# A change to a kernel

A Trainium2 kernel in Tile. Each change is traced through the code before it is run; then its result is given, and at the end why.

## The inputs

From the reference program:

~~~python
kernel_name = 'mk_adj_resnorm_d2_adj_1024_38a92d'
def setup_inputs(seed: int = 0):
    np.random.seed(seed)
    _w = jnp.asarray
    def _rec_inputs():
        import jax
        import jax.numpy as jnp
        _gk = jax.random.key(seed)
        x = -0.0003929 + 0.9999 * jax.random.normal(jax.random.fold_in(_gk, 1), (32, 512, 1024), jnp.float32)
        _w = (1.0 + jnp.arange(512, dtype=jnp.float32)) ** -0.5
        _w = _w / _w.mean()
        _pij = jnp.clip(0.0625 * _w[:, None] * _w[None, :], 0.0, 1.0)
        _a = jax.random.uniform(jax.random.fold_in(_gk, 2), (512, 512)) < _pij
        _a = jnp.logical_or(_a, jnp.swapaxes(_a, -1, -2))
        _a = jnp.logical_or(_a, jnp.eye(512, dtype=bool))
        _af = _a.astype(jnp.float32)
        _af = _af * jax.random.uniform(jax.random.fold_in(_gk, 3), (512, 512), jnp.float32, 0.05, 0.198159)
        adj = _af
        return x, adj
    x, adj = _rec_inputs()
    def _L0_gnn_setup():
        import jax, jax.numpy as jnp
        import numpy as np
        NEG_SLOPE = 0.01
        key = jax.random.key(seed)
        k1, k2, k3, k4, k5 = jax.random.split(key, 5)
        B, C, N, O = (32, 512, 1024, 512)
        x = jax.random.normal(k1, (B, C, N), dtype=jnp.float32)
        wq = jax.random.normal(k2, (C,), dtype=jnp.float32) * (1.0 / np.sqrt(C))
        wk = jax.random.normal(k3, (C,), dtype=jnp.float32) * (1.0 / np.sqrt(C))
        wm = jax.random.normal(k4, (O, C), dtype=jnp.float32) * (1.0 / np.sqrt(C))
        bm = jax.random.normal(k5, (O,), dtype=jnp.float32) * 0.01
        return {'x': x, 'wq': wq, 'wk': wk, 'wm': wm, 'bm': bm}
    _L0_gnn_all = _L0_gnn_setup()
    _L0_gnn_in = {k: v for k, v in _L0_gnn_all.items() if k in ('wq', 'wk', 'bm', )}
    del _L0_gnn_all
    def _L1_gnn_setup():
        import jax, jax.numpy as jnp
        import numpy as np
        DIM = 199
        K_HOP = 3
        def _khop_support(n, k):
            A = np.eye(n, dtype=np.float64)
            idx = np.arange(n)
            A[idx, (idx + 1) % n] = 1.0
            A[(idx + 1) % n, idx] = 1.0
            S = np.linalg.matrix_power(A, k)
            return (S > 0).astype(np.float32)
        key = jax.random.key(seed)
        kx, kk = jax.random.split(key)
        batch, n, f = (256, DIM, 1024)
        x = jax.random.normal(kx, (batch, n, f), dtype=jnp.float32)
        support = jnp.asarray(_khop_support(n, K_HOP))
        limit = float(np.sqrt(6.0 / (n + n)))
        kernel = jax.random.uniform(kk, (n, n), minval=-limit, maxval=limit, dtype=jnp.float32)
        bias = jnp.zeros((f,), dtype=jnp.float32)
        return {'x': x, 'support': support, 'kernel': kernel, 'bias': bias}
    _L1_gnn_all = _L1_gnn_setup()
    _L1_gnn_in = {k: v for k, v in _L1_gnn_all.items() if k in ('bias', )}
    del _L1_gnn_all
    return {
        "x": x,
        "adj": adj,
        "L0_gnn_wq": _L0_gnn_in["wq"],
        "L0_gnn_wk": _L0_gnn_in["wk"],
        "L0_gnn_bm": _L0_gnn_in["bm"],
        "L1_gnn_bias": _L1_gnn_in["bias"],
    }
~~~

## The kernel

This version passes the check below.

~~~python
from contextlib import ExitStack
import concourse.bass as bass
import concourse.tile as tile
from concourse import mybir
from concourse.masks import make_identity
from concourse._compat import with_exitstack
F32 = mybir.dt.float32
BF16 = mybir.dt.bfloat16
I8 = mybir.dt.int8
U32 = mybir.dt.uint32
AF = mybir.ActivationFunctionType
ALU = mybir.AluOpType
AX = mybir.AxisListType
NEG_SLOPE = 0.01
EPS = 1e-5
TINY = 2.0**-126
FAR = -1e30
@with_exitstack
def gat_gcn_resnorm_kernel(
    ctx: ExitStack,
    tc: tile.TileContext,
    x: bass.AP,
    adj: bass.AP,
    wq: bass.AP,
    wk: bass.AP,
    bm: bass.AP,
    bias: bass.AP,
    out: bass.AP,
):
    nc = tc.nc
    P = 128
    B, C, N = x.shape
    CT = C // P
    NT = N // P
    H = 512
    NH = N // H
    CE = C // 2 + 1
    ZW = C + 2
    G = P // 2
    RH = 60
    R = 2 * RH
    NB = N // R + 1
    LAST = N - (NB - 1) * R
    TL = 48
    NS = 2 * ((NB - 1) * RH + TL)
    const = ctx.enter_context(tc.tile_pool(name="const", bufs=1))
    xpool = ctx.enter_context(tc.tile_pool(name="xpool", bufs=12))
    tpool = ctx.enter_context(tc.tile_pool(name="tpool", bufs=2))
    ypool = ctx.enter_context(tc.tile_pool(name="ypool", bufs=4))
    vpool = ctx.enter_context(tc.tile_pool(name="vpool", bufs=4))
    junk = ctx.enter_context(tc.tile_pool(name="junk", bufs=1))
    small = ctx.enter_context(tc.tile_pool(name="small", bufs=3))
    ps_mm = ctx.enter_context(tc.tile_pool(name="ps_mm", bufs=3, space=bass.MemoryType.PSUM))
    ps_t = ctx.enter_context(tc.tile_pool(name="ps_t", bufs=1, space=bass.MemoryType.PSUM))
    dram = ctx.enter_context(tc.tile_pool(name="dram", bufs=1, space=bass.MemoryType.DRAM))
    ident = const.tile([P, P], F32, name="ident")
    make_identity(nc, ident)
    mhalf = const.tile([P, 1], F32, name="mhalf")
    nc.vector.memset(mhalf, -0.5)
    adj_sb = const.tile([P, CT, C], F32, name="adj_sb")
    nc.sync.dma_start(out=adj_sb, in_=adj.rearrange("(r p) c -> p r c", p=P))
    wq_sb = const.tile([P, CT], F32, name="wq_sb")
    nc.scalar.dma_start(out=wq_sb, in_=wq.rearrange("(t p) -> p t", p=P))
    wk_sb = const.tile([P, CT], F32, name="wk_sb")
    nc.scalar.dma_start(out=wk_sb, in_=wk.rearrange("(t p) -> p t", p=P))
    bm_sb = const.tile([P, CT], F32, name="bm_sb")
    nc.scalar.dma_start(out=bm_sb, in_=bm.rearrange("(t p) -> p t", p=P))
    bias_bc = const.tile([P, N], F32, name="bias_bc")
    nc.scalar.dma_start(out=bias_bc, in_=bias.partition_broadcast(P))
    tri = const.tile([P, 2, G], F32, name="tri")
    nc.vector.memset(tri, 1.0)
    for half in range(2):
        p0 = half * G
        nc.gpsimd.affine_select(
            out=tri[p0 : p0 + G, 0, :], in_=tri[p0 : p0 + G, 0, :], pattern=[[-2, G]],
            compare_op=ALU.is_ge, fill=0.0, base=half * RH, channel_multiplier=1,
        )
        nc.gpsimd.affine_select(
            out=tri[p0 : p0 + G, 1, :], in_=tri[p0 : p0 + G, 1, :], pattern=[[2, G]],
            compare_op=ALU.is_ge, fill=0.0, base=-2 - half * RH, channel_multiplier=-1,
        )
    nc.vector.memset(tri[:, :, 0:1], 1.0)
    for row, i in ((0, 0), (G, 1)):
        nc.vector.memset(tri[row : row + 1, i, :], 1.0)
        nc.vector.memset(tri[row : row + 1, 1 - i, :], 0.0)
    el = const.tile([P, 2], F32, name="el")
    nc.vector.memset(el[:, 0:1], 1.0)
    nc.vector.memset(el[:, 1:2], NEG_SLOPE)
    nc.vector.memset(el[0:1, :], 0.0)
    nc.vector.memset(el[G : G + 1, :], 0.0)
    nel = const.tile([P, 2], F32, name="nel")
    nc.vector.tensor_scalar(nel, el, -1.0, None, ALU.mult)
    first = const.tile([P, 2 * N - P], BF16, name="first")
    nc.vector.memset(first, TINY)
    nc.gpsimd.affine_select(
        out=first, in_=first, pattern=[[-1, 2 * N - P]], compare_op=ALU.is_ge,
        fill=0.0, base=N - P - 1, channel_multiplier=1,
    )
    zrow = const.tile([P, NT, ZW], F32, name="zrow")
    zs = const.tile([P, NB, ZW], F32, name="zs")
    nc.vector.memset(zs, 0.0)
    nc.vector.memset(zs[:, :, 0:1], FAR)
    nc.vector.memset(zs[:, :, C + 1 : ZW], 1.0)
    for row in (0, G):
        nc.vector.memset(zs[row : row + 1, :, C + 1 : ZW], 0.0)
    xs = {}
    def load(b, ct):
        xt = xpool.tile([P, N], F32, name=f"x_{b}_{ct}", tag="x")
        nc.sync.dma_start(out=xt, in_=x[b, ct * P : (ct + 1) * P, :])
        xs.setdefault(b, []).append(xt)
    for b in range(3):
        for ct in range(CT):
            load(b, ct)
    tdb = [dram.tile([3 * NS, ZW], F32, name=f"td{i}", tag=f"td{i}") for i in range(2)]
    for td in tdb:
        nc.sync.dma_start(
            out=td.rearrange("(s u) c -> s u c", u=3)[N:NS, 0, :], in_=zs[P + N - NS : P, 0, :]
        )
        odd = td.rearrange("(s w u) c -> s w (u c)", w=2, u=3)
        for r in range(0, NS // 2, P):
            n = min(P, NS // 2 - r)
            nc.sync.dma_start(
                out=odd[r : r + n, 1, ZW : 3 * ZW],
                in_=zs[0:n, 0:2, :].rearrange("p j c -> p (j c)"),
            )
    wmT = const.tile([P, CT, ZW], F32, name="wmT")
    for ct in range(CT):
        pt = ps_mm.tile([P, C], F32, name=f"pt_{ct}", tag="mm")
        for ot in range(CT):
            nc.tensor.transpose(
                pt[:, ot * P : (ot + 1) * P], adj_sb[:, ot, ct * P : (ct + 1) * P], ident
            )
        if ct % 2:
            nc.scalar.copy(wmT[:, ct, 1 : C + 1], pt)
        else:
            nc.vector.tensor_copy(wmT[:, ct, 1 : C + 1], pt)
    nc.vector.tensor_copy(wmT[:, :, 0], wq_sb)
    nc.vector.tensor_copy(wmT[:, :, C + 1], wk_sb)
    w1 = adj_sb
    nc.vector.tensor_tensor(w1, adj_sb, adj_sb, ALU.mult)
    for ct in range(CT):
        nc.vector.tensor_tensor(
            w1[:, ct, ct * P : (ct + 1) * P], w1[:, ct, ct * P : (ct + 1) * P], ident, ALU.add
        )
    lo, hi = slice(0, H), slice(H, N)
    nc.vector.tensor_tensor(bias_bc[:, hi], bias_bc[:, hi], bias_bc[:, lo], ALU.subtract)
    C2 = C // 2
    ws = const.tile([P, 3, CT // 2, C2], F32, name="ws")
    a11, a12 = w1[:, 0 : CT // 2, 0:C2], w1[:, CT // 2 : CT, 0:C2]
    a21, a22 = w1[:, 0 : CT // 2, C2:C], w1[:, CT // 2 : CT, C2:C]
    nc.vector.tensor_tensor(ws[:, 0], a21, a22, ALU.add)
    nc.vector.tensor_tensor(ws[:, 1], ws[:, 0], a11, ALU.subtract)
    nc.vector.tensor_tensor(ws[:, 2], a12, ws[:, 1], ALU.subtract)
    nc.vector.tensor_tensor(a21, a11, a21, ALU.subtract)
    quarters = {
        "A11": a11, "A12": a12, "A22": a22,
        "S1": ws[:, 0], "S2": ws[:, 1], "S3": a21, "S4": ws[:, 2],
    }
    lq = const.tile([P, 2 * NB * G], F32, name="lq")
    lw = lq.rearrange("p (k g) -> p k g", g=G)
    rows = const.tile([P, NT, 3 * ZW], F32, name="rows")
    room = {
        ("T1", 0): (5, 2), ("T2", 0): (5, 0), ("T2", 1): (5, 1),
        ("T1", 1): (6, 0), ("T3", 1): (6, 2), ("T3", 0): (6, 1),
        ("T4", 0): (7, 0), ("T4", 1): (7, 2),
    }
    info = {}
    ys = {}
    vs = {}
    ranks = {}
    due = {}
    us = {}
    ops = {}
    zps = {}
    tabs = {}
    tds = {}
    mixes = {}
    bws = {}
    qbs = {}
    tops = {}
    def project(b, nt, part):
        xb = xs[b]
        if part == 0:
            zps[b, nt] = ps_mm.tile([P, 2, H], F32, name=f"zp_{b}_{nt}", tag="mm")
        zp = zps[b, nt]
        for ct in range(part * CT // 2, (part + 1) * CT // 2):
            for h in range(2):
                nc.tensor.matmul(
                    zp[:, h, 0:CE],
                    xb[ct][:, nt * P : (nt + 1) * P],
                    wmT[:, ct, h * CE : (h + 1) * CE],
                    start=(ct == 0),
                    stop=(ct == CT - 1),
                )
        if part == 1:
            nc.scalar.copy(
                zrow[:, nt, :].rearrange("p (h c) -> p h c", h=2), zps.pop((b, nt))[:, :, 0:CE]
            )
    def peak(b):
        tops[b] = small.tile([P, 1], F32, name=f"q8_{b}", tag="q8")
        nc.vector.tensor_reduce(tops[b], zrow[:, :, 0], AX.X, ALU.max)
        kc = small.tile([P, NT], F32, name=f"kc_{b}", tag="kc")
        nc.vector.tensor_copy(kc, zrow[:, :, C + 1])
        nc.vector.memset(zrow[:, :, C + 1], 1.0)
        info[b] = kc
    def spread(b, to="lq"):
        pool, tag = (ps_mm, "mm") if to == "v" else (ps_t, "t")
        qb = pool.tile([P, N], F32, name=f"qb_{b}", tag=tag)
        for nt in range(NT):
            nc.tensor.transpose(
                qb[:, nt * P : (nt + 1) * P], zrow[:, nt, 0:1].to_broadcast([P, P]), ident
            )
        mx = ps_mm.tile([P, N], F32, name=f"mx_{b}", tag="mm")
        nc.tensor.transpose(mx[:, 0:P], tops.pop(b).to_broadcast([P, P]), ident)
        qmax = small.tile([P, 1], F32, name=f"qmax_{b}", tag="qmax")
        bw = small.tile([P, 2], F32, name=f"bw_{b}", tag="bw")
        nc.vector.tensor_reduce(qmax, mx[:, 0:P], AX.X, ALU.max)
        nc.vector.tensor_scalar(bw, nel, qmax, None, ALU.mult)
        if to == "v":
            qs = vpool.tile([P, N], F32, name=f"qs_{b}", tag="v")
            nc.scalar.copy(qs, qb)
            qb = qs
        else:
            qs = lq[:, 0:N]
            nc.scalar.copy(qs, qb)
        td = tdb[b % 2]
        rank = small.tile([P, NT], F32, name=f"rank_{b}", tag="rank")
        ranki = small.tile([P, NT], U32, name=f"ranki_{b}", tag="ranki")
        sgn = small.tile([P, NT], F32, name=f"sgn_{b}", tag="sgn")
        ranks[b] = (rank, ranki)
        tds[b] = td
        bws[b] = bw
        info[b] = (qs, info[b], sgn, qmax)
        qbs[b] = qb
    def place(b, nt):
        rank, ranki = ranks[b]
        qs = qbs[b]
        o = N - P - nt * P
        lt = junk.tile([P, N], I8, name=f"lt_{b}_{nt}", tag="lt")
        nc.vector.scalar_tensor_tensor(
            lt, qs, zrow[:, nt, 0:1], first[:, o : o + N],
            ALU.subtract, ALU.is_lt, accum_out=rank[:, nt : nt + 1],
        )
        nc.vector.tensor_scalar(ranki[:, nt : nt + 1], rank[:, nt : nt + 1], 3.0, None, ALU.mult)
    def send(b, nt):
        td, ranki = tds[b], ranks[b][1]
        sc = nc.gpsimd.indirect_dma_start(
            out=td[:, :],
            out_offset=bass.IndirectOffsetOnAxis(ap=ranki[:, nt : nt + 1], axis=0),
            in_=zrow[:, nt, :],
            in_offset=None,
            bounds_check=3 * N - 3,
            oob_is_err=False,
        )
        tc.declare_no_dep(sc.ins, group=f"sc_{b}", reason="ranks are distinct")
        tc.add_to_no_dep_group(f"sc_{b}", sc.ins)
    def order(b, nt):
        place(b, nt)
        send(b, nt)
    def count(b, nt):
        qs, kc, sgn, qmax = info[b]
        sg = junk.tile([P, N], I8, name=f"sg_{b}_{nt}", tag="sg")
        nc.scalar.activation(
            sg, qs, AF.Sign, bias=kc[:, nt : nt + 1], accum_out=sgn[:, nt : nt + 1]
        )
    def share(b):
        qs, kc, sgn, qmax = info[b]
        half = small.tile([P, NT], U32, name=f"half_{b}", tag="half")
        nc.vector.tensor_scalar(half, sgn, -0.25, 0.25 * N - 0.25, ALU.mult, ALU.add)
        idx = small.tile([P, NT], U32, name=f"idx_{b}", tag="idx")
        nc.vector.tensor_scalar(idx, half, 2.0, None, ALU.mult)
        t = small.tile([P, 2, NT], F32, name=f"tk_{b}", tag="tk")
        nc.vector.tensor_scalar(t[:, 0, :], kc, qmax, 0.0, ALU.add, ALU.min)
        nc.vector.tensor_scalar(t[:, 1, :], kc, qmax, 0.0, ALU.add, ALU.max)
        tl = small.tile([P, NT], F32, name=f"tl_{b}", tag="tl")
        nc.vector.scalar_tensor_tensor(tl, t[:, 0, :], NEG_SLOPE, t[:, 1, :], ALU.mult, ALU.add)
        ac = small.tile([P, NT, 3], F32, name=f"ac_{b}", tag="ac")
        nc.scalar.activation(ac[:, :, 1], t[:, 0, :], AF.Exp, scale=1.0 - NEG_SLOPE)
        nc.scalar.activation(ac[:, :, 2], t[:, 1, :], AF.Exp, scale=NEG_SLOPE - 1.0)
        info[b] = (idx, ac, kc, tl)
    def fetch(b):
        zd = tds[b].rearrange("(s u) c -> s u c", u=3)
        full = zd[0 : (NB - 1) * R, 0, :].rearrange("(j q p) c -> q p j c", q=2, p=RH)
        for half in range(2):
            r = (NB - 1) * R + half * RH
            n = min(RH, N - r)
            nc.sync.dma_start(
                out=zs[half * G + 1 : half * G + 1 + n, NB - 1, :], in_=zd[r : r + n, 0, :]
            )
        for j0, j1 in ((0, 2), (NB - 2, NB - 1), (2, NB - 2)):
            for half in range(2):
                nc.sync.dma_start(
                    out=zs[half * G + 1 : half * G + 1 + RH, j0:j1, :],
                    in_=full[half, :, j0:j1, :],
                )
    def weigh(b, part):
        bw = bws[b]
        if part == 0:
            w = small.tile([P, 2, NB], F32, name=f"w_{b}", tag="w")
            tabs[b] = w
        w = tabs[b]
        some = ((NB - 2, NB), (0, 2)) if part == 0 else ((0, NB - 2), (2, NB))
        for i, (j0, j1) in enumerate(some):
            nc.scalar.activation(
                w[:, i, j0:j1], zs[:, j0:j1, 0], AF.Exp,
                bias=bw[:, i : i + 1], scale=el[:, i : i + 1],
            )
        for i, (j0, j1) in enumerate(some):
            if part == 1:
                j0, j1 = max(j0, 1), min(j1, NB - 1)
            k = j0 - 1 if i == 0 else NB - 1 + j0
            nc.vector.tensor_tensor(
                lw[:, k : k + j1 - j0],
                tri[:, i, :].unsqueeze(1).to_broadcast([P, j1 - j0, G]),
                w[:, i, j0:j1].unsqueeze(2).to_broadcast([P, j1 - j0, G]),
                ALU.mult,
            )
        if part == 1:
            ends = w.rearrange("p i j -> p (i j)")[:, 0 : 2 * NB : 2 * NB - 1]
            nc.vector.tensor_tensor(
                lw[:, 2 * NB - 2 :], tri, ends.unsqueeze(2).to_broadcast([P, 2, G]), ALU.mult
            )
    def table(b, step, by=nc.gpsimd, pool=ps_t):
        td = tds[b].rearrange("(s w u) c -> s w u c", w=2, u=3)
        tp = pool.tile([P, 2, H], F32, name=f"tp_{b}_{step}", tag="t" if pool is ps_t else "mm")
        js = (NB - 1 - step, step)
        ks = (js[0] - 1 if js[0] else 2 * NB - 2, 2 * NB - 1 if js[1] == NB - 1 else NB - 1 + js[1])
        for h in range(2):
            for i, j in enumerate(js):
                nc.tensor.matmul(
                    tp[i * G : (i + 1) * G, h, 0:CE], lw[:, ks[i], :],
                    zs[:, j, h * CE : (h + 1) * CE], start=True, stop=True,
                )
        ts = tpool.tile([P, ZW], F32, name=f"ts_{b}_{step}", tag="ts")
        nc.scalar.copy(ts.rearrange("p (h c) -> p h c", h=2), tp[:, :, 0:CE])
        for i, j in enumerate(js):
            to = j - 1 + 2 * i
            if 0 <= to < NB and i == 0:
                by.tensor_copy(zs[0:1, to, 1:ZW], ts[0:1, 1:ZW])
            elif 0 <= to < NB:
                nc.scalar.copy(zs[G : G + 1, to, 1:ZW], ts[G : G + 1, 1:ZW])
        for i, j in enumerate(js):
            n = RH if j < NB - 1 else TL
            nc.sync.dma_start(
                out=td[j * RH : j * RH + n, 0, 1 + i, :], in_=ts[i * G + 1 : i * G + 1 + n, :]
            )
    def pick(b, mt):
        idx = info[b][0]
        nc.gpsimd.indirect_dma_start(
            out=rows[:, mt, :],
            out_offset=None,
            in_=tds[b].rearrange("(s u) c -> s (u c)", u=3),
            in_offset=bass.IndirectOffsetOnAxis(ap=idx[:, mt : mt + 1], axis=0),
            bounds_check=N,
            oob_is_err=False,
        )
    def own(b, k0=0, k1=NT):
        idx, ac, kc, tl = info[b]
        if k0 == 0:
            g = rows.rearrange("p k (u c) -> p k u c", u=3)
            ra = small.tile([P, NT, 3], F32, name=f"ra_{b}", tag="ra")
            mixes[b] = (g, ra)
        g, ra = mixes[b]
        n, ks = k1 - k0, slice(k0, k1)
        t = small.tile([P, NT], F32, name=f"s_{b}_{k0}", tag="s")[:, 0:n]
        nc.vector.tensor_tensor(t, g[:, ks, 0, 0], kc[:, ks], ALU.add)
        nc.vector.scalar_tensor_tensor(t, t, NEG_SLOPE, t, ALU.mult, ALU.max)
        nc.vector.tensor_tensor(t, t, tl[:, ks], ALU.subtract)
        nc.scalar.activation(ac[:, ks, 0], t, AF.Exp)
    def norm(b, k0=0, k1=NT):
        idx, ac, kc, tl = info[b]
        g, ra = mixes[b]
        n, ks = k1 - k0, slice(k0, k1)
        den = small.tile([P, NT], F32, name=f"den_{b}_{k0}", tag="den")[:, 0:n]
        nc.vector.tensor_tensor(ra[:, ks], g[:, ks, :, C + 1], ac[:, ks], ALU.mult)
        nc.vector.tensor_reduce(den, ra[:, ks], AX.X, ALU.add)
        nc.vector.reciprocal(den, den)
        nc.vector.tensor_tensor(
            ra[:, ks], ac[:, ks], den.unsqueeze(2).to_broadcast([P, n, 3]), ALU.mult
        )
    def shares(b, k0=0, k1=NT):
        own(b, k0, k1)
        norm(b, k0, k1)
    def scale(b, some):
        g, ra = mixes[b]
        for k in some:
            u = g[:, k, 1, 1 : C + 1]
            nc.scalar.activation(u, u, AF.Copy, scale=ra[:, k, 1:2])
    def gain(b, some):
        g, ra = mixes[b]
        for k in some:
            u = g[:, k, 1, 1 : C + 1]
            for i in (2, 0):
                nc.vector.scalar_tensor_tensor(
                    u, g[:, k, i, 1 : C + 1], ra[:, k, i : i + 1], u, ALU.mult, ALU.add
                )
            us.setdefault(b, []).append(u)
    def stats(key, t):
        who = "_".join(str(i) for i in key)
        st = small.tile([P, NH, 6], F32, name=f"st_{who}", tag="st")
        for h in range(NH):
            nc.vector.bn_stats(st[:, h, :], t[:, h * H : (h + 1) * H])
        mv = small.tile([P, 2], F32, name=f"mv_{who}", tag="mv")
        nc.vector.bn_aggr(mv, st)
        due[key] = [t, mv]
    def root(*key):
        mv = due[key][1]
        rs = small.tile([P, 1], F32, name="rs_" + "_".join(str(i) for i in key), tag="rs")
        nc.gpsimd.tensor_scalar(rs, mv[:, 1:2], EPS, None, ALU.add)
        nc.gpsimd.tensor_tensor(rs, rs, mhalf, ALU.pow)
        due[key].append(rs)
    def shift(*key):
        t, mv, rs = due[key]
        nb = small.tile([P, 1], F32, name="nb_" + "_".join(str(i) for i in key), tag="nb")
        nc.vector.scalar_tensor_tensor(nb, mv[:, 0:1], -1.0, rs, ALU.mult, ALU.mult)
        due[key].append(nb)
    def apply(*key, by=None):
        t, mv, rs, nb = due.pop(key)
        if by is None:
            nc.scalar.activation(t, t, AF.Identity, bias=nb, scale=rs)
        else:
            by.tensor_scalar(t, t, rs, nb, ALU.mult, ALU.add)
    def turn(b, ot):
        ub = us[b]
        op = ps_mm.tile([P, N], F32, name=f"op_{b}_{ot}", tag="mm")
        for mt in range(NT):
            nc.tensor.transpose(
                op[:, mt * P : (mt + 1) * P], ub[mt][:, ot * P : (ot + 1) * P], ident
            )
        t = ypool.tile([P, N], F32, name=f"y_{b}_{ot}", tag="y")
        nc.scalar.activation(t, op, AF.Relu, bias=bm_sb[:, ot : ot + 1])
        ys.setdefault(b, []).append(t)
    def join(b, ot):
        if ot > 0:
            shift(0, b, ot - 1)
        t = ys[b][ot]
        nc.vector.tensor_tensor(t, t, xs[b][ot], ALU.add)
        stats((0, b, ot), t)
        if ot > 0:
            apply(0, b, ot - 1)
    def sums(b, *some):
        yt = ys[b]
        for name, a in some:
            k, u = room[name, a]
            t = rows[:, k, u * ZW : u * ZW + H]
            t1, t2 = [rows[:, k, u * ZW : u * ZW + H] for k, u in (room["T1", a], room["T2", a])]
            y1, y2 = yt[a], yt[CT // 2 + a]
            of, less = {
                "T1": (y1[:, hi], y1[:, lo]), "T2": (y2[:, hi], t1),
                "T3": (y2[:, hi], y1[:, hi]), "T4": (y2[:, lo], t2),
            }[name]
            (nc.gpsimd if a and name != "T1" else nc.vector).tensor_tensor(t, of, less, ALU.subtract)
    def layer1(b):
        yt = ys[b]
        def part(name, a):
            if name[0] == "Y":
                return yt[(CT // 2) * (name[1] == "2") + a][:, lo if name[2] == "1" else hi]
            k, u = room[name, a]
            return rows[:, k, u * ZW : u * ZW + H]
        def make(w, y, m):
            if m == 0 or b == B - 1 and w in ("S4", "A12"):
                ops[b, w] = ps_mm.tile([P, 2, H], F32, name=f"o{w}_{b}_{m}", tag="mm")
            for a in range(CT // 2):
                nc.tensor.matmul(
                    ops[b, w][:, m, :], quarters[w][:, a, m * P : (m + 1) * P], part(y, a),
                    start=(a == 0), stop=(a == CT // 2 - 1),
                )
        def read(mt, half, w, m, *of):
            if (b, mt) not in vs:
                vs[b, mt] = vpool.tile([P, N], F32, name=f"v_{b}_{mt}", tag="v")
            x0 = ops[b, w][:, m, :] if w else vs[b, mt][:, half]
            x1 = bias_bc[:, half] if not of else vs[b, of[0]][:, of[1]]
            nc.vector.tensor_tensor(vs[b, mt][:, half], x0, x1, ALU.add)
        mul, get = [], {}
        for w, y in (
            ("A11", "Y11"), ("S1", "T1"), ("S2", "T2"), ("S3", "T3"),
            ("A22", "T4"), ("S4", "Y22"), ("A12", "Y21"),
        ):
            for m in range(2):
                mul.append(lambda w=w, y=y, m=m: make(w, y, m))
        for m in range(2):
            u, v = m, 2 + m
            for name, what in (
                ("c1", (u, lo, "A11", m)),
                ("c5", (v, hi, "S1", m)),
                ("u2", (u, hi, "S2", m, u, lo)),
                ("u3", (v, lo, "S3", m, u, hi)),
                ("u4", (u, hi, None, m, v, hi)),
                ("22", (v, hi, None, m, v, lo)),
                ("21", (v, lo, "A22", m, v, lo)),
                ("12", (u, hi, "S4", m, u, hi)),
                ("11", (u, lo, "A12", m, u, lo)),
            ):
                get[name, m] = lambda what=what: read(*what)
        def reads(*names):
            for name in names:
                for m in range(2):
                    get[name, m]()
        return mul, get, reads
    def stats1(b, *some):
        for mt in some:
            stats((1, b, mt), vs[b, mt])
    def roots(b, *some):
        for mt in some:
            root(1, b, mt)
    def ready(b, *some):
        for mt in some:
            shift(1, b, mt)
        for mt in some:
            apply(1, b, mt)
            store(b, mt)
    def store(b, mt):
        nc.sync.dma_start(out=out[b, mt * P : (mt + 1) * P, :], in_=vs.pop((b, mt)))
    def rest(b, after):
        mul, get, reads = layer1(b)
        names = (("c1",), ("c5",), ("u2",), ("u3", "u4", "22"), ("21",), ("12",), ("11",))
        for i in range(len(mul)):
            mul[i]()
            if i == 0:
                sums(b, ("T2", 0), ("T2", 1), ("T3", 1), ("T3", 0), ("T4", 1), ("T4", 0))
            for name in names[i // 2]:
                if b == B - 1 and i > 9:
                    get[name, i % 2]()
                elif i % 2:
                    reads(name)
            after(i)
    def last(b):
        parts = {}
        def half(mt, h):
            if mt not in parts:
                parts[mt] = small.tile([P, NH, 6], F32, name=f"st_1_{b}_{mt}", tag="st")
            nc.vector.bn_stats(parts[mt][:, h, :], vs[b, mt][:, h * H : (h + 1) * H])
        def whole(mt):
            t = vs[b, mt]
            mv = small.tile([P, 2], F32, name=f"mv_1_{b}_{mt}", tag="mv")
            nc.vector.bn_aggr(mv, parts[mt])
            due[1, b, mt] = [t, mv]
            root(1, b, mt)
            shift(1, b, mt)
            t, mv, rs, nb = due.pop((1, b, mt))
            nc.scalar.activation(t[:, lo], t[:, lo], AF.Identity, bias=nb, scale=rs)
            nc.vector.tensor_scalar(t[:, hi], t[:, hi], rs, nb, ALU.mult, ALU.add)
            for some in (lo, hi):
                nc.sync.dma_start(out=out[b, mt * P : (mt + 1) * P, some], in_=t[:, some])
        def after(i):
            if i in (0, 2):
                stats1(b - 1, i, i + 1)
                roots(b - 1, i, i + 1)
                ready(b - 1, i, i + 1)
            if i == 9:
                stats1(b, 2, 3)
                roots(b, 2, 3)
            if i == 10:
                half(0, 1)
            if i == 11:
                half(1, 1)
                ready(b, 2, 3)
            if i in (12, 13):
                half(i - 12, 0)
                whole(i - 12)
        rest(b, after)
    def phase(s, mid, new):
        mul, get, reads = layer1(s)
        def rank(*some):
            for nt in some:
                place(new, nt)
                count(new, nt)
        mul[0]()
        mul[1]()
        rank(0, 1)
        sums(s, ("T2", 0), ("T2", 1), ("T3", 1))
        pick(mid, 0)
        pick(mid, 1)
        mul[2]()
        mul[3]()
        rank(2)
        sums(s, ("T3", 0), ("T4", 1))
        get["c1", 0]()
        for nt in range(3):
            send(new, nt)
            pick(mid, nt + 2)
        rank(3)
        get["c1", 1]()
        sums(s, ("T4", 0))
        mul[4]()
        mul[5]()
        rank(4, 5)
        pick(mid, 5)
        send(new, 3)
        reads("c5")
        mul[6]()
        mul[7]()
        rank(6)
        pick(mid, 6)
        send(new, 4)
        send(new, 5)
        get["u2", 0]()
        rank(7)
        get["u2", 1]()
        mul[8]()
        mul[9]()
        pick(mid, 7)
        send(new, 6)
        send(new, 7)
        fetch(new)
        reads("u3", "u4", "22")
        mul[10]()
        mul[11]()
        reads("21")
        mul[12]()
        mul[13]()
        shares(mid, 0, NT // 2)
        scale(mid, range(NT // 2))
        reads("12")
        gain(mid, (0, 1))
        reads("11")
        gain(mid, (2, 3))
    def begin():
        for z in range(NT):
            project(0, z, 0)
            project(0, z, 1)
        peak(0)
        spread(0, "v")
        for nt in range(NT):
            order(0, nt)
        fetch(0)
        for z in range(NT):
            if z == NT - 2:
                weigh(0, 0)
            if z == NT - 1:
                weigh(0, 1)
            project(1, z, 0)
            if z == NT - 1:
                table(0, 0)
            project(1, z, 1)
            count(0, z)
        table(0, 1)
        share(0)
        peak(1)
        spread(1, "v")
        for z in range(NT):
            step = 2 * z + 2
            for nt in range(2 * z, 2 * z + 2):
                if nt < NT:
                    place(1, nt)
            project(2, z, 0)
            if step < NB:
                table(0, step)
            if z < NT // 2:
                send(1, 2 * z)
            project(2, z, 1)
            if step + 1 < NB:
                table(0, step + 1)
            if z < NT // 2:
                send(1, 2 * z + 1)
            if z == NT // 2 - 1:
                for mt in range(NT):
                    pick(0, mt)
                fetch(1)
            if z >= NT // 2 - 1:
                for nt in range(2 * z - 6, min(2 * z - 4, NT)):
                    count(1, nt)
        share(1)
        peak(2)
    def opening():
        shares(0, 0, NT // 2)
        scale(0, range(NT // 2))
        gain(0, range(NT // 2))
        weigh(1, 0)
        table(1, 0)
        shares(0, NT // 2, NT)
        scale(0, range(NT // 2, NT))
        table(1, 1)
        gain(0, (4, 5))
        weigh(1, 1)
        table(1, 2)
        gain(0, (6, 7))
        for ot in range(CT):
            turn(0, ot)
            if ot == CT - 1:
                sums(0, ("T1", 0), ("T1", 1))
            table(1, 3 + ot)
            join(0, ot)
            root(0, 0, ot)
            load(3, ot)
        table(1, NB - 2, pool=ps_mm)
        spread(2)
        table(1, NB - 1, pool=ps_mm)
        shift(0, 0, CT - 1)
        apply(0, 0, CT - 1)
        phase(0, 1, 2)
    def slot(s):
        new, mid, old = s + 2, s + 1, s - 1
        tz = NT // 2
        for z in range(NT):
            step, ot = 2 * (z - tz), z - tz
            if z == NT - 1:
                turn(s, CT - 1)
                sums(s, ("T1", 0), ("T1", 1))
            project(new, z, 0)
            if step >= 0:
                table(mid, step)
            if ot == 0:
                roots(old, 0, 1)
            if ot > 0:
                root(0, s, ot - 1)
            if ot == 2:
                roots(old, 2, 3)
            if z == NT - 1:
                join(s, CT - 1)
            if 0 <= ot < CT - 1:
                turn(s, ot)
            project(new, z, 1)
            if z == 0:
                shares(s, NT // 2, NT)
                scale(s, (4, 5))
                gain(s, (4, 5))
            if z == 1:
                scale(s, (6, 7))
                gain(s, (6,))
            if z == 2:
                weigh(mid, 0)
                gain(s, (7,))
            if z == 3:
                stats1(old, 0, 1)
            if step == 0:
                weigh(mid, 1)
            if step >= 0:
                table(mid, step + 1, pool=ps_mm if z == NT - 1 else ps_t)
            if step == 4:
                share(mid)
            if 0 <= ot < CT - 1:
                join(s, ot)
            if ot == 0:
                for mt in (0, 1):
                    shift(1, old, mt)
                    apply(1, old, mt, by=nc.vector)
                    store(old, mt)
            if ot == 1:
                stats1(old, 2, 3)
            if ot == 2:
                for mt in (2, 3):
                    shift(1, old, mt)
            if new + 1 < B and z >= tz:
                load(new + 1, ot)
        root(0, s, CT - 1)
        peak(new)
        spread(new)
        table(mid, NB - 1, pool=ps_mm)
        shift(0, s, CT - 1)
        apply(0, s, CT - 1)
        for mt in (2, 3):
            apply(1, old, mt)
            store(old, mt)
        phase(s, mid, new)
    def end():
        s, mid, old = B - 2, B - 1, B - 3
        shares(s, NT // 2, NT)
        scale(s, range(NT // 2, NT))
        gain(s, (4, 5))
        weigh(mid, 0)
        table(mid, 0)
        gain(s, (6,))
        table(mid, 1)
        gain(s, (7,))
        weigh(mid, 1)
        for ot in range(CT):
            turn(s, ot)
            if ot == CT - 1:
                sums(s, ("T1", 0), ("T1", 1))
            table(mid, 2 + ot)
            join(s, ot)
            root(0, s, ot)
        shift(0, s, CT - 1)
        apply(0, s, CT - 1)
        share(mid)
        def after(i):
            if i in (0, 2, 4):
                table(mid, CT + 2 + i // 2)
            if i in (0, 2):
                stats1(old, i, i + 1)
                roots(old, i, i + 1)
                ready(old, i, i + 1)
            if i == 5:
                for mt in range(6):
                    pick(mid, mt)
            if i in (7, 9):
                pick(mid, 6 + (i - 7) // 2)
            if i == 11:
                shares(mid, 0, NT // 2)
                scale(mid, range(NT // 2))
                gain(mid, range(NT // 2))
        rest(s, after)
        shares(mid, NT // 2, NT)
        scale(mid, range(NT // 2, NT))
        gain(mid, range(NT // 2, NT))
        for ot in range(CT):
            turn(mid, ot)
            if ot == CT - 1:
                sums(mid, ("T1", 0), ("T1", 1))
            join(mid, ot)
            root(0, mid, ot)
        shift(0, mid, CT - 1)
        apply(0, mid, CT - 1)
        last(mid)
    with tc.manual_schedule():
        begin()
        opening()
        for s in range(1, B - 2):
            slot(s)
        end()
_INS = ["x", "adj", "L0_gnn_wq", "L0_gnn_wk", "L0_gnn_bm", "L1_gnn_bias"]
_OUTS = [((32, 512, 1024), "float32")]
def kernel(**inputs):
    import numpy as _np
    import concourse.bacc as _bacc
    import concourse.tile as _tile
    from concourse import mybir as _mybir
    from concourse.bass_utils import run_bass_kernel_spmd as _run
    nc = _bacc.Bacc("TRN2", target_bir_lowering=False, num_devices=1)
    arrays, args = {}, []
    for name in _INS:
        a = _np.ascontiguousarray(inputs[name])
        arrays[f"in_{name}_dram"] = a
        args.append(nc.dram_tensor(f"in_{name}_dram", a.shape, _mybir.dt.from_np(a.dtype), kind="ExternalInput").ap())
    for i, (shape, dtype) in enumerate(_OUTS):
        dt = _mybir.dt.from_np(_np.dtype(dtype))
        args.append(nc.dram_tensor(f"out_{i}_dram", shape, dt, kind="ExternalOutput").ap())
    with _tile.TileContext(nc) as tc:
        gat_gcn_resnorm_kernel(tc, *args)
    r = _run(nc, [arrays], core_ids=[0])
    got = tuple(r.results[0][f"out_{i}_dram"] for i in range(len(_OUTS)))
    return got[0]
~~~

## The check

Each version is built for the chip and then run in the instruction-level simulator with its race detector on. The run must end, and the outputs must be finite and agree with the reference within bounds. A version can fail by a data race, a semaphore race, a deadlock, NaN or inf, wrong values, a read of memory that it has not written, or a refusal by the build. The simulator fills memory that was never written with NaN and refuses most reads of bytes that still belong to an earlier tile. Tile gives a tile its slot at its first write; tiles of one tag take their slots in the order in which the code first writes them, while other ready work may be reordered; a deadlock over slots is found when the kernel is built.

## Change 1, to the kernel above

~~~diff
--- before.py
+++ after.py
@@ -45,11 +45,12 @@
     NS = 2 * ((NB - 1) * RH + TL)
     const = ctx.enter_context(tc.tile_pool(name="const", bufs=1))
     xpool = ctx.enter_context(tc.tile_pool(name="xpool", bufs=12))
-    tpool = ctx.enter_context(tc.tile_pool(name="tpool", bufs=2))
+    tpool = ctx.enter_context(tc.tile_pool(name="tpool", bufs=3))
     ypool = ctx.enter_context(tc.tile_pool(name="ypool", bufs=4))
     vpool = ctx.enter_context(tc.tile_pool(name="vpool", bufs=4))
     junk = ctx.enter_context(tc.tile_pool(name="junk", bufs=1))
     small = ctx.enter_context(tc.tile_pool(name="small", bufs=3))
+    single = ctx.enter_context(tc.tile_pool(name="single", bufs=1))
     ps_mm = ctx.enter_context(tc.tile_pool(name="ps_mm", bufs=3, space=bass.MemoryType.PSUM))
     ps_t = ctx.enter_context(tc.tile_pool(name="ps_t", bufs=1, space=bass.MemoryType.PSUM))
     dram = ctx.enter_context(tc.tile_pool(name="dram", bufs=1, space=bass.MemoryType.DRAM))
@@ -224,24 +225,26 @@
             qs = lq[:, 0:N]
             nc.scalar.copy(qs, qb)
         td = tdb[b % 2]
-        rank = small.tile([P, NT], F32, name=f"rank_{b}", tag="rank")
-        ranki = small.tile([P, NT], U32, name=f"ranki_{b}", tag="ranki")
-        sgn = small.tile([P, NT], F32, name=f"sgn_{b}", tag="sgn")
+        rank = single.tile([P, NT], F32, name=f"rank_{b}", tag="rank")
+        ranki = single.tile([P, NT], U32, name=f"ranki_{b}", tag="ranki")
+        sgn = single.tile([P, NT], F32, name=f"sgn_{b}", tag="sgn")
         ranks[b] = (rank, ranki)
         tds[b] = td
         bws[b] = bw
         info[b] = (qs, info[b], sgn, qmax)
         qbs[b] = qb
-    def place(b, nt):
+    def place(b, *some):
         rank, ranki = ranks[b]
         qs = qbs[b]
-        o = N - P - nt * P
-        lt = junk.tile([P, N], I8, name=f"lt_{b}_{nt}", tag="lt")
-        nc.vector.scalar_tensor_tensor(
-            lt, qs, zrow[:, nt, 0:1], first[:, o : o + N],
-            ALU.subtract, ALU.is_lt, accum_out=rank[:, nt : nt + 1],
-        )
-        nc.vector.tensor_scalar(ranki[:, nt : nt + 1], rank[:, nt : nt + 1], 3.0, None, ALU.mult)
+        for nt in some:
+            o = N - P - nt * P
+            lt = junk.tile([P, N], I8, name=f"lt_{b}_{nt}", tag="lt")
+            nc.vector.scalar_tensor_tensor(
+                lt, qs, zrow[:, nt, 0:1], first[:, o : o + N],
+                ALU.subtract, ALU.is_lt, accum_out=rank[:, nt : nt + 1],
+            )
+        n0, n1 = some[0], some[-1] + 1
+        nc.vector.tensor_scalar(ranki[:, n0:n1], rank[:, n0:n1], 3.0, None, ALU.mult)
     def send(b, nt):
         td, ranki = tds[b], ranks[b][1]
         sc = nc.gpsimd.indirect_dma_start(
@@ -254,9 +257,6 @@
         )
         tc.declare_no_dep(sc.ins, group=f"sc_{b}", reason="ranks are distinct")
         tc.add_to_no_dep_group(f"sc_{b}", sc.ins)
-    def order(b, nt):
-        place(b, nt)
-        send(b, nt)
     def count(b, nt):
         qs, kc, sgn, qmax = info[b]
         sg = junk.tile([P, N], I8, name=f"sg_{b}_{nt}", tag="sg")
@@ -265,16 +265,16 @@
         )
     def share(b):
         qs, kc, sgn, qmax = info[b]
-        half = small.tile([P, NT], U32, name=f"half_{b}", tag="half")
+        half = single.tile([P, NT], U32, name=f"half_{b}", tag="half")
         nc.vector.tensor_scalar(half, sgn, -0.25, 0.25 * N - 0.25, ALU.mult, ALU.add)
-        idx = small.tile([P, NT], U32, name=f"idx_{b}", tag="idx")
+        idx = single.tile([P, NT], U32, name=f"idx_{b}", tag="idx")
         nc.vector.tensor_scalar(idx, half, 2.0, None, ALU.mult)
-        t = small.tile([P, 2, NT], F32, name=f"tk_{b}", tag="tk")
+        t = single.tile([P, 2, NT], F32, name=f"tk_{b}", tag="tk")
         nc.vector.tensor_scalar(t[:, 0, :], kc, qmax, 0.0, ALU.add, ALU.min)
         nc.vector.tensor_scalar(t[:, 1, :], kc, qmax, 0.0, ALU.add, ALU.max)
-        tl = small.tile([P, NT], F32, name=f"tl_{b}", tag="tl")
+        tl = single.tile([P, NT], F32, name=f"tl_{b}", tag="tl")
         nc.vector.scalar_tensor_tensor(tl, t[:, 0, :], NEG_SLOPE, t[:, 1, :], ALU.mult, ALU.add)
-        ac = small.tile([P, NT, 3], F32, name=f"ac_{b}", tag="ac")
+        ac = single.tile([P, NT, 3], F32, name=f"ac_{b}", tag="ac")
         nc.scalar.activation(ac[:, :, 1], t[:, 0, :], AF.Exp, scale=1.0 - NEG_SLOPE)
         nc.scalar.activation(ac[:, :, 2], t[:, 1, :], AF.Exp, scale=NEG_SLOPE - 1.0)
         info[b] = (idx, ac, kc, tl)
@@ -296,7 +296,7 @@
     def weigh(b, part):
         bw = bws[b]
         if part == 0:
-            w = small.tile([P, 2, NB], F32, name=f"w_{b}", tag="w")
+            w = single.tile([P, 2, NB], F32, name=f"w_{b}", tag="w")
             tabs[b] = w
         w = tabs[b]
         some = ((NB - 2, NB), (0, 2)) if part == 0 else ((0, NB - 2), (2, NB))
@@ -358,11 +358,11 @@
         idx, ac, kc, tl = info[b]
         if k0 == 0:
             g = rows.rearrange("p k (u c) -> p k u c", u=3)
-            ra = small.tile([P, NT, 3], F32, name=f"ra_{b}", tag="ra")
+            ra = single.tile([P, NT, 3], F32, name=f"ra_{b}", tag="ra")
             mixes[b] = (g, ra)
         g, ra = mixes[b]
         n, ks = k1 - k0, slice(k0, k1)
-        t = small.tile([P, NT], F32, name=f"s_{b}_{k0}", tag="s")[:, 0:n]
+        t = single.tile([P, NT], F32, name=f"s_{b}_{k0}", tag="s")[:, 0:n]
         nc.vector.tensor_tensor(t, g[:, ks, 0, 0], kc[:, ks], ALU.add)
         nc.vector.scalar_tensor_tensor(t, t, NEG_SLOPE, t, ALU.mult, ALU.max)
         nc.vector.tensor_tensor(t, t, tl[:, ks], ALU.subtract)
@@ -371,7 +371,7 @@
         idx, ac, kc, tl = info[b]
         g, ra = mixes[b]
         n, ks = k1 - k0, slice(k0, k1)
-        den = small.tile([P, NT], F32, name=f"den_{b}_{k0}", tag="den")[:, 0:n]
+        den = single.tile([P, NT], F32, name=f"den_{b}_{k0}", tag="den")[:, 0:n]
         nc.vector.tensor_tensor(ra[:, ks], g[:, ks, :, C + 1], ac[:, ks], ALU.mult)
         nc.vector.tensor_reduce(den, ra[:, ks], AX.X, ALU.add)
         nc.vector.reciprocal(den, den)
@@ -430,14 +430,18 @@
         t = ypool.tile([P, N], F32, name=f"y_{b}_{ot}", tag="y")
         nc.scalar.activation(t, op, AF.Relu, bias=bm_sb[:, ot : ot + 1])
         ys.setdefault(b, []).append(t)
-    def join(b, ot):
+    def add(b, ot):
+        t = ys[b][ot]
+        nc.vector.tensor_tensor(t, t, xs[b][ot], ALU.add)
+    def settle(b, ot):
         if ot > 0:
             shift(0, b, ot - 1)
-        t = ys[b][ot]
-        nc.vector.tensor_tensor(t, t, xs[b][ot], ALU.add)
-        stats((0, b, ot), t)
+        stats((0, b, ot), ys[b][ot])
         if ot > 0:
             apply(0, b, ot - 1)
+    def join(b, ot):
+        add(b, ot)
+        settle(b, ot)
     def sums(b, *some):
         yt = ys[b]
         for name, a in some:
@@ -449,7 +453,7 @@
                 "T1": (y1[:, hi], y1[:, lo]), "T2": (y2[:, hi], t1),
                 "T3": (y2[:, hi], y1[:, hi]), "T4": (y2[:, lo], t2),
             }[name]
-            (nc.gpsimd if a and name != "T1" else nc.vector).tensor_tensor(t, of, less, ALU.subtract)
+            nc.vector.tensor_tensor(t, of, less, ALU.subtract)
     def layer1(b):
         yt = ys[b]
         def part(name, a):
@@ -467,7 +471,8 @@
                 )
         def read(mt, half, w, m, *of):
             if (b, mt) not in vs:
-                vs[b, mt] = vpool.tile([P, N], F32, name=f"v_{b}_{mt}", tag="v")
+                pool, tag = (xpool, "x") if b >= B - 2 else (vpool, "v")
+                vs[b, mt] = pool.tile([P, N], F32, name=f"v_{b}_{mt}", tag=tag)
             x0 = ops[b, w][:, m, :] if w else vs[b, mt][:, half]
             x1 = bias_bc[:, half] if not of else vs[b, of[0]][:, of[1]]
             nc.vector.tensor_tensor(vs[b, mt][:, half], x0, x1, ALU.add)
@@ -517,7 +522,7 @@
         for i in range(len(mul)):
             mul[i]()
             if i == 0:
-                sums(b, ("T2", 0), ("T2", 1), ("T3", 1), ("T3", 0), ("T4", 1), ("T4", 0))
+                sums(b, ("T2", 0), ("T2", 1), ("T3", 0), ("T3", 1), ("T4", 0), ("T4", 1))
             for name in names[i // 2]:
                 if b == B - 1 and i > 9:
                     get[name, i % 2]()
@@ -531,11 +536,12 @@
                 parts[mt] = small.tile([P, NH, 6], F32, name=f"st_1_{b}_{mt}", tag="st")
             nc.vector.bn_stats(parts[mt][:, h, :], vs[b, mt][:, h * H : (h + 1) * H])
         def whole(mt):
-            t = vs[b, mt]
+            half(mt, 0)
             mv = small.tile([P, 2], F32, name=f"mv_1_{b}_{mt}", tag="mv")
             nc.vector.bn_aggr(mv, parts[mt])
-            due[1, b, mt] = [t, mv]
+            due[1, b, mt] = [vs[b, mt], mv]
             root(1, b, mt)
+        def done(mt):
             shift(1, b, mt)
             t, mv, rs, nb = due.pop((1, b, mt))
             nc.scalar.activation(t[:, lo], t[:, lo], AF.Identity, bias=nb, scale=rs)
@@ -543,10 +549,11 @@
             for some in (lo, hi):
                 nc.sync.dma_start(out=out[b, mt * P : (mt + 1) * P, some], in_=t[:, some])
         def after(i):
-            if i in (0, 2):
-                stats1(b - 1, i, i + 1)
-                roots(b - 1, i, i + 1)
-                ready(b - 1, i, i + 1)
+            if i in (3, 5):
+                stats1(b - 1, i - 3, i - 2)
+                roots(b - 1, i - 3, i - 2)
+            if i in (5, 7):
+                ready(b - 1, i - 5, i - 4)
             if i == 9:
                 stats1(b, 2, 3)
                 roots(b, 2, 3)
@@ -556,52 +563,53 @@
                 half(1, 1)
                 ready(b, 2, 3)
             if i in (12, 13):
-                half(i - 12, 0)
                 whole(i - 12)
         rest(b, after)
+        done(0)
+        done(1)
     def phase(s, mid, new):
         mul, get, reads = layer1(s)
         def rank(*some):
+            place(new, *some)
             for nt in some:
-                place(new, nt)
                 count(new, nt)
         mul[0]()
         mul[1]()
-        rank(0, 1)
-        sums(s, ("T2", 0), ("T2", 1), ("T3", 1))
         pick(mid, 0)
         pick(mid, 1)
+        rank(0, 1)
+        send(new, 0)
+        send(new, 1)
+        sums(s, ("T2", 0), ("T2", 1))
         mul[2]()
         mul[3]()
-        rank(2)
-        sums(s, ("T3", 0), ("T4", 1))
+        pick(mid, 2)
+        pick(mid, 3)
         get["c1", 0]()
-        for nt in range(3):
-            send(new, nt)
-            pick(mid, nt + 2)
-        rank(3)
+        rank(2, 3)
+        send(new, 2)
+        send(new, 3)
+        pick(mid, 4)
+        sums(s, ("T3", 0), ("T3", 1))
         get["c1", 1]()
-        sums(s, ("T4", 0))
         mul[4]()
         mul[5]()
+        pick(mid, 5)
+        sums(s, ("T4", 0), ("T4", 1))
         rank(4, 5)
-        pick(mid, 5)
-        send(new, 3)
+        send(new, 4)
+        send(new, 5)
         reads("c5")
         mul[6]()
         mul[7]()
-        rank(6)
         pick(mid, 6)
-        send(new, 4)
-        send(new, 5)
-        get["u2", 0]()
-        rank(7)
-        get["u2", 1]()
+        rank(6, 7)
+        send(new, 6)
+        send(new, 7)
+        reads("u2")
         mul[8]()
         mul[9]()
         pick(mid, 7)
-        send(new, 6)
-        send(new, 7)
         fetch(new)
         reads("u3", "u4", "22")
         mul[10]()
@@ -621,8 +629,10 @@
             project(0, z, 1)
         peak(0)
         spread(0, "v")
-        for nt in range(NT):
-            order(0, nt)
+        for nt in range(0, NT, 2):
+            place(0, nt, nt + 1)
+            send(0, nt)
+            send(0, nt + 1)
         fetch(0)
         for z in range(NT):
             if z == NT - 2:
@@ -640,9 +650,8 @@
         spread(1, "v")
         for z in range(NT):
             step = 2 * z + 2
-            for nt in range(2 * z, 2 * z + 2):
-                if nt < NT:
-                    place(1, nt)
+            if 2 * z < NT:
+                place(1, 2 * z, 2 * z + 1)
             project(2, z, 0)
             if step < NB:
                 table(0, step)
@@ -656,34 +665,36 @@
             if z == NT // 2 - 1:
                 for mt in range(NT):
                     pick(0, mt)
+                nc.vector.tensor_copy(zs[32:33, 0, 0:1], rows[32:33, NT // 2 - 1, 0:1])
                 fetch(1)
             if z >= NT // 2 - 1:
                 for nt in range(2 * z - 6, min(2 * z - 4, NT)):
                     count(1, nt)
-        share(1)
-        peak(2)
-    def opening():
-        shares(0, 0, NT // 2)
-        scale(0, range(NT // 2))
+            if z == NT - 2:
+                shares(0, 0, NT // 2)
+                scale(0, range(NT // 2))
         gain(0, range(NT // 2))
         weigh(1, 0)
+    def opening():
         table(1, 0)
+        peak(2)
+        table(1, 1)
+        weigh(1, 1)
         shares(0, NT // 2, NT)
         scale(0, range(NT // 2, NT))
-        table(1, 1)
         gain(0, (4, 5))
-        weigh(1, 1)
         table(1, 2)
         gain(0, (6, 7))
+        table(1, 3)
+        share(1)
         for ot in range(CT):
             turn(0, ot)
             if ot == CT - 1:
                 sums(0, ("T1", 0), ("T1", 1))
-            table(1, 3 + ot)
+            table(1, 4 + ot, pool=ps_t if ot < CT - 1 else ps_mm)
             join(0, ot)
             root(0, 0, ot)
             load(3, ot)
-        table(1, NB - 2, pool=ps_mm)
         spread(2)
         table(1, NB - 1, pool=ps_mm)
         shift(0, 0, CT - 1)
@@ -702,14 +713,17 @@
                 table(mid, step)
             if ot == 0:
                 roots(old, 0, 1)
-            if ot > 0:
-                root(0, s, ot - 1)
+            if ot == 1:
+                root(0, s, 0)
             if ot == 2:
                 roots(old, 2, 3)
             if z == NT - 1:
-                join(s, CT - 1)
+                add(s, CT - 1)
             if 0 <= ot < CT - 1:
                 turn(s, ot)
+            if z == NT - 1:
+                shift(0, s, CT - 2)
+                apply(0, s, CT - 2)
             project(new, z, 1)
             if z == 0:
                 shares(s, NT // 2, NT)
@@ -731,6 +745,8 @@
                 share(mid)
             if 0 <= ot < CT - 1:
                 join(s, ot)
+                if ot > 0:
+                    root(0, s, ot)
             if ot == 0:
                 for mt in (0, 1):
                     shift(1, old, mt)
@@ -743,8 +759,9 @@
                     shift(1, old, mt)
             if new + 1 < B and z >= tz:
                 load(new + 1, ot)
+        peak(new)
+        stats((0, s, CT - 1), ys[s][CT - 1])
         root(0, s, CT - 1)
-        peak(new)
         spread(new)
         table(mid, NB - 1, pool=ps_mm)
         shift(0, s, CT - 1)
@@ -777,23 +794,21 @@
         def after(i):
             if i in (0, 2, 4):
                 table(mid, CT + 2 + i // 2)
-            if i in (0, 2):
-                stats1(old, i, i + 1)
-                roots(old, i, i + 1)
-                ready(old, i, i + 1)
+            if i in (3, 5):
+                stats1(old, i - 3, i - 2)
+                roots(old, i - 3, i - 2)
+            if i in (5, 7):
+                ready(old, i - 5, i - 4)
             if i == 5:
                 for mt in range(6):
                     pick(mid, mt)
             if i in (7, 9):
                 pick(mid, 6 + (i - 7) // 2)
-            if i == 11:
-                shares(mid, 0, NT // 2)
-                scale(mid, range(NT // 2))
-                gain(mid, range(NT // 2))
         rest(s, after)
-        shares(mid, NT // 2, NT)
-        scale(mid, range(NT // 2, NT))
-        gain(mid, range(NT // 2, NT))
+        for k in (0, NT // 2):
+            shares(mid, k, k + NT // 2)
+            scale(mid, range(k, k + NT // 2))
+            gain(mid, range(k, k + NT // 2))
         for ot in range(CT):
             turn(mid, ot)
             if ot == CT - 1:
~~~

### Trace

1. The hunks in diff order.
   - `tpool` goes from 2 to 3 slots, and a `single` pool with one slot per tag is added.
   - `rank`, `ranki`, `sgn`, `half`, `idx`, `tk`, `tl`, `ac`, `w`, `ra`, `s` and `den` move to `single`.
   - `place` takes several column blocks, and `order` goes.
   - `join` splits into `add` and `settle`.
   - `sums` runs wholly on the vector engine.
   - `vs` of the last two batches uses tag "x".
   - `rest` reorders its sums. `last` splits `whole` and `done`, and shifts its `after` indices.
   - `phase` reorders picks, sends and sums.
   - `begin` adds a one-element copy into `zs` and moves `shares(0, …)`, `scale` and `weigh(1, 0)`.
   - `opening` moves `peak(2)`, `share(1)` and the table steps.
   - `slot` moves roots, `add`, `peak` and `stats`.
   - `end` shifts its indices and defers the first half of `shares(mid, …)`.

2. Does SBUF still fit? In bytes per partition:
   - x 49152, ts 3 × 2080 = 6240, y 16384, v 16384, junk 2048.
   - ident 512, adj 8192, bias 4096, tri 512, first 3840, zrow 16448, zs 18528, wmT 8224, ws 6144, lq 4608, rows 49344.
   - Small constants about 192, `small` about 864, `single` about 608 (32-byte rounding).

   The sum is about 212320. The Trainium skill's SBUF page gives about 208 KiB usable. It fits by some 500 bytes.

3. Do single slots starve?
   - `sgn_1` is read by `share(1)` in `opening`; `sgn_2` is first written by `count(2, 0)` in `phase(0, 1, 2)`, later.
   - `ac_0` and `tl_0` are last read by `shares(0, 4, 8)`, now ahead of `share(1)`.
   - In `slot`, `shares(s, 4, 8)` runs at z=0 and `share(mid)` at z=6.
   - `ra_mid` is first written in `phase`, after `gain(s, (7,))` at z=2.
   - `idx_s` has its last pick in the previous phase.
   - `w_b` is finished by `weigh(b, 1)` before the next batch.

   Every release stands ahead of the next first write.

4. Is the new copy harmful? `nc.vector.tensor_copy(zs[32:33, 0, 0:1], rows[32:33, NT // 2 - 1, 0:1])` reads what `pick(0, 3)` wrote. At z=3 table step 8 of batch 0 is already issued. `fetch(1)` then overwrites rows 1 to 60 of block 0, row 32 included. Both operands are SBUF in one quadrant. Harmless.

5. Do the opening's tables find their weights? Part 0 fills `lw` 6, 7 and 8, 9. Step 0 uses 7 and 8; step 1 uses 6 and 9; part 1 precedes step 2. Loop steps are 4 to 7. Step 8 uses 16 and 17, floats from 1024 on, outside `lq[:, 0:N]` that `spread(2)` writes. Covered.

6. Does `slot` keep its statistics ordered? Root 0 comes at z=5 before `join(s, 1)`, root 1 after that join, root 2 after `join(s, 2)` at z=6. At z=7 `shift(0, s, 2)` finds rs 2. `stats((0, s, 3), …)` follows `add(s, 3)`. Live `mv` peaks at old 2, old 3 and s2, three slots. Live `rs` at the last root is old 2, old 3 and s3, also three. No excess here.

7. Do the moved `after` calls in `end` and `last` fit three slots? At i=3, `stats1(…, 0, 1)` writes two `mv`. At i=5, `stats1(…, 2, 3)` comes before `ready(…, 0, 1)`, whose `shift` is the last reader of `mv` 0. The fourth `mv` thus wants a slot whose release stands later on the vector engine. In strict code order that is a cycle. If `shift` 0, whose inputs are ready, may be taken ahead, the slot frees. The printed lines name `tc.manual_schedule()` without its definition, so this stays a possible deadlock, not a settled one.

8. Do the "x" slots serve `vs`? Loads stop at batch B-1. The four tiles of B-2 take slots of batch B-3's joined inputs, and those of B-1 take batch B-2's. Twelve slots suffice.

9. Phase order against `rows`. `room` puts T1 at (5,2) and (6,0), T2 at (5,0) and (5,1), T3 at (6,1) and (6,2), T4 at (7,0) and (7,2). `pick(mid, 5)` writes all of `rows[:, 5, :]`, `pick(mid, 6)` block 6, `pick(mid, 7)` block 7.
   - T1 is consumed by mul 2, 3 and T2 by mul 4, 5. Are those the only readers of block 5?
   - No: `"T2": (y2[:, hi], t1)` reads T1, and `"T4": (y2[:, lo], t2)` reads T2.
   - New T2 sums come after `rank(0, 1)`, before any pick of block 5, so T1 is intact there.
   - The new lines then run `mul[4]()`, `mul[5]()`, `pick(mid, 5)`, `sums(s, ("T4", 0), ("T4", 1))`.
   - For a=0, `t2` is `rows[:, 5, 0:512]`; for a=1 it is `rows[:, 5, 514:1026]`. Both lie inside the 1542 floats the gather has just been told to replace.

   Formerly T4 of a=1 was formed before `rank(3)` and T4 of a=0 before `mul[4]`, with the pick after both.

10. Could tracking restore the old order? The dependency follows code order: the pick waits for the matmuls reading T2, and the subtraction waits for the pick. So no race exists, and T4 becomes `y2[lo]` minus gathered row data of batch mid on every schedule. The gathered rows are written and finite. T4 goes through `("A22", "T4")` into mul 8, 9 and then `("21", …)`, the `lo` half of output blocks 2 and 3. The row statistics of those blocks then shift too.
    - First trip: `phase(0, 1, 2)`, batch 0. A middle one: s=15 is the same. Last: s=29. The `rest` path has no such pick before its sums at i=0, so batches 30 and 31 escape.

11. Remaining picks: 6 comes after mul 6, 7 (T3's only readers), and 7 after mul 8, 9 (T4's). Sends follow their pair's `ranki`, and `fetch(new)` follows all sends. `place` writes `ranki[:, n0:n1]` after both accumulations. These hold.

12. Forecast: the certain fault is `pick(mid, 5)` ahead of the T4 sums, giving finite but wrong outputs in half of the rows of thirty batches. The fourth `mv` would be met earlier, at the build, but depends on whether ready work may pass it. The overwritten T2 holds under every order, so wrong values rank first.

Verdict before the run: it gives wrong values (chance of passing: 4 in 100).

### Result

The version deadlocked.

~~~text
DeadlockException: Deadlock detected!
Tile mv_1_29_3_18149 (needed by I-18150, InstBNStatsAggregate from kernel.py::404) is waiting for a slot of tag 'mv' of pool 'small' (bufs=3); all of that tag's slots are held by mv_1_29_0_18112, mv_1_29_1_18117, mv_1_29_2_18144.
Tile oA12_30_0_18222 (needed by I-18223, InstMatmult from kernel.py::468) is waiting for a slot of tag 'mm' of pool 'ps_mm' (bufs=3); all of that tag's slots are held by oA22_30_0_18205, oS3_30_0_18183, oS4_30_0_18215.
If the tiles on a line above must be live at the same time, raise bufs= for their tag or give some of them another tag.
  line 844, in kernel: with _tile.TileContext(nc) as tc:
~~~

## Trying a fix

Step 7: `mv_1_29_3` waits at i=5 while `mv_1_29_0`, `_1`, `_2` hold all three slots; `ready(old, 0, 1)` stands behind it, so `oA12_30` starves too. `last` repeats the order. Steps 9 and 10 give the hidden fault: `pick(mid, 5)` precedes T4. Reordering supplies both.

~~~diff
--- before.py
+++ after.py
@@ -550,9 +550,9 @@
                 nc.sync.dma_start(out=out[b, mt * P : (mt + 1) * P, some], in_=t[:, some])
         def after(i):
+            if i in (5, 7):
+                ready(b - 1, i - 5, i - 4)
             if i in (3, 5):
                 stats1(b - 1, i - 3, i - 2)
                 roots(b - 1, i - 3, i - 2)
-            if i in (5, 7):
-                ready(b - 1, i - 5, i - 4)
             if i == 9:
                 stats1(b, 2, 3)
@@ -595,6 +595,6 @@
         mul[4]()
         mul[5]()
+        sums(s, ("T4", 0), ("T4", 1))
         pick(mid, 5)
-        sums(s, ("T4", 0), ("T4", 1))
         rank(4, 5)
         send(new, 4)
@@ -795,9 +795,9 @@
             if i in (0, 2, 4):
                 table(mid, CT + 2 + i // 2)
+            if i in (5, 7):
+                ready(old, i - 5, i - 4)
             if i in (3, 5):
                 stats1(old, i - 3, i - 2)
                 roots(old, i - 3, i - 2)
-            if i in (5, 7):
-                ready(old, i - 5, i - 4)
             if i == 5:
                 for mt in range(6):
~~~

At i=5 the shifts of tiles 0 and 1 now precede the `mv` writes of 2 and 3, so no more than three are live; `last` gets the same order. Both T4 sums read T2 before the gather replaces block 5. No tile or byte is added. The remaining risk is a fault the build stop hid, in the tail's moved calls. Their slot counts hold when recounted, so passing is likely. Chance of passing: 85 in 100.

The patched version passed the check.

The pass confirms the three hunks together: the build's deadlock is gone and the values agree. No run shows the `last` hunk or the T4 hunk needed by itself, and the patched version was not run on a chip. The patch cures both faults. It gives up letting the second pair's statistics run ahead of the first pair's `shift`, and the gather into block 5 now waits for both T4 sums.

## Why change 1 failed

A slot frees only after its tile's last access, and here that access, the read by `shift` inside `ready`, was queued on the vector engine behind the writer that needed the slot. The code gives the order and the message shows the wait. Before the change `ready` followed `stats1` and `roots` inside the same i, so a pair's `mv` was freed before the next pair was written.

The T4 fault has its own rule: dependencies follow code order, so a sum written after a gather reads what the gather brought. Formerly both T4 sums stood before `pick(mid, 5)`.

On a chip. The build stops while the instructions are being ordered, so no program exists and nothing reaches a chip.

The trace in hindsight. Step 7 reached the exact place: "The fourth `mv` thus wants a slot whose release stands later on the vector engine." It then left the matter "a possible deadlock" because `shift` might be taken ahead, and step 12 ranked wrong values above it. The printed `with tc.manual_schedule():` around the calls from `begin()` to `end()` pointed to code order, which made the cycle the likely first result. Step 12 itself noted that it would be met at the build, before any value exists.

The fault of steps 9 and 10 stands in the code, but no run showed it: the build stopped first, and the patched version forms T4 before the pick. The byte sum of step 2 and the slot counts of step 6 hold on a recount, and the pass bears them out.

To carry over. When a change delays the last reader of a tile, or moves the next first write of its tag ahead of that reader, under `tc.manual_schedule()`, count the live tiles of the tag against `bufs` in code order; if a first write finds no free slot and the release it needs stands behind it, on the same engine or through a chain of waits over others, treat it as a build deadlock that precedes any wrong value.
